# A change to a kernel

A Trainium2 kernel in raw Bass. Each change is traced through the code before it is run; then its result is given, and at the end why.

## The inputs

From the reference program:

~~~python
kernel_name = 'mk_seq_postln_d1_jaxref_r4_0c7530'
_drawn_inputs = setup_inputs
def setup_inputs(seed: int=0):
    np.random.seed(seed)
    _w = jnp.asarray
    def _L0_attn_setup():
        import jax, jax.numpy as jnp
        import numpy as np
        B, T, D = (1, 1024, 256)
        H, KD, VD = (16, 64, 64)
        MIN_THETA, MAX_THETA = (1.0, 10000.0)
        def _sin_cos(t, d, dtype):
            half = d // 2
            p = jnp.arange(half, dtype=dtype) / (half - 1)
            thetas = MIN_THETA * (MAX_THETA / MIN_THETA) ** p
            pos = jnp.arange(t, dtype=dtype)[:, None] / thetas[None, :]
            return (jnp.sin(pos), jnp.cos(pos))
        def _rope(x, sin, cos):
            d = x.shape[-1] // 2
            x_hi, x_lo = (x[..., :d], x[..., d:])
            y_lo = x_lo * cos + x_hi * sin
            y_hi = x_hi * cos - x_lo * sin
            return jnp.concatenate([y_lo, y_hi], axis=-1)
        key = jax.random.key(seed)
        k0, k1, k2 = jax.random.split(key, 3)
        x = jax.random.normal(k0, (B, T, D), dtype=jnp.float32)
        W_in = jax.random.normal(k1, ((2 * KD + VD) * H, D), dtype=jnp.float32) * 0.02
        b_in = jnp.zeros(((2 * KD + VD) * H,), dtype=jnp.float32)
        W_out = jax.random.normal(k2, (D, H * VD), dtype=jnp.float32) * 0.02
        b_out = jnp.zeros((D,), dtype=jnp.float32)
        return {'x': x, 'W_in': W_in, 'b_in': b_in, 'W_out': W_out, 'b_out': b_out}
    _L0_attn_in = _L0_attn_setup()
    def _L0_ffn_setup():
        import jax, jax.numpy as jnp
        import numpy as np
        N_EXPERTS = 16
        TOP_K = int(N_EXPERTS * 0.2)
        EPS = 1e-12
        key = jax.random.key(seed)
        ks = jax.random.split(key, 6)
        B, T, D, H, E = (4, 256, 256, 512, N_EXPERTS)
        x = jax.random.normal(ks[0], (B, T, D), dtype=jnp.float32)
        gate = jax.random.normal(ks[1], (D, E), dtype=jnp.float32)
        W1 = jax.random.normal(ks[2], (E, D, H), dtype=jnp.float32) * (1.0 / np.sqrt(D))
        b1 = jax.random.normal(ks[3], (E, H), dtype=jnp.float32) * 0.02
        W2 = jax.random.normal(ks[4], (E, H, D), dtype=jnp.float32) * (1.0 / np.sqrt(H))
        b2 = jax.random.normal(ks[5], (E, D), dtype=jnp.float32) * 0.02
        return {'x': x, 'gate': gate, 'W1': W1, 'b1': b1, 'W2': W2, 'b2': b2}
    _L0_ffn_in = _L0_ffn_setup()
    _d = {'L0_attn_x': _L0_attn_in['x'], 'L0_attn_W_in': _L0_attn_in['W_in'], 'L0_attn_b_in': _L0_attn_in['b_in'], 'L0_attn_W_out': _L0_attn_in['W_out'], 'L0_attn_b_out': _L0_attn_in['b_out'], 'L0_ffn_gate': _L0_ffn_in['gate'], 'L0_ffn_W1': _L0_ffn_in['W1'], 'L0_ffn_b1': _L0_ffn_in['b1'], 'L0_ffn_W2': _L0_ffn_in['W2'], 'L0_ffn_b2': _L0_ffn_in['b2']}
    _x0 = _d['L0_attn_x']
    _d['L0_attn_x'] = jax.random.normal(jax.random.fold_in(jax.random.key(seed), 1), (4, 1024, 256), dtype=_x0.dtype)
    del _x0
    return _d
def setup_inputs(seed=0):
    import zlib
    import numpy as np
    out = dict(_drawn_inputs(seed))
    spreads = {'L0_attn_b_in': (0.0, 0.1), 'L0_attn_b_out': (0.0, 0.1)}
    factors = {'L0_ffn_b1': 5.124, 'L0_ffn_b2': 3.541}
    for name, (base, spread) in spreads.items():
        noise = np.random.default_rng([zlib.crc32(name.encode()), seed]).standard_normal(out[name].shape)
        drawn = base * np.exp(spread * noise) if base else spread * noise
        out[name] = jnp.asarray(drawn.astype(out[name].dtype))
    for name, factor in factors.items():
        out[name] = (out[name] * factor).astype(out[name].dtype)
    return out
~~~

## The kernel

This version passes the check below. Parts that the changes do not touch are left out, as marked.

~~~python
from contextlib import ExitStack
import numpy as np
import concourse.bass as bass
from concourse import mybir
ALU = mybir.AluOpType
ACT = mybir.ActivationFunctionType
AX_X = mybir.AxisListType.X
F32 = mybir.dt.float32
F32R = mybir.dt.float32r
BF16 = mybir.dt.bfloat16
F16 = mybir.dt.float16
I32 = mybir.dt.int32
U32 = mybir.dt.uint32
P = 128
B, T, D = 4, 1024, 256
H, HD = 16, 64
HALF = HD // 2
NTOK = B * T
TILES = NTOK // P
TB = T // P
DK = D // P
PAIRS = H // 2
STEPS = B * PAIRS
MASKED = -1.0e30
EPS = 1e-5
# ... lines 26 to 34 left out
M5.0+ r2++ G1- r3++ z0 M5.1+ o1- M6.0+ R0 M6.1+ R1 M7.0+ R2 R3 G0 z1 M7.1+ o2- M8.0+ M8.1+ M9.0+ o3- M9.1+ M10.0+
# ... lines 36 to 52 left out
def root_guess(engine, link, variance, value, root, factor):
    link(engine.tensor_scalar(value, variance, EPS, None, ALU.add))
    link(engine.tensor_copy(factor, value.bitcast(I32)))
    link(engine.tensor_scalar(root.bitcast(I32), factor, -0.5, float(0x5F3759DF), ALU.mult, ALU.add))
def root_step(engine, link, value, root, factor):
    link(engine.tensor_tensor(factor, root, root, ALU.mult))
    link(engine.tensor_tensor(factor, factor, value, ALU.mult))
    link(engine.tensor_scalar(factor, factor, -0.5, 1.5, ALU.mult, ALU.add))
    link(engine.tensor_tensor(root, root, factor, ALU.mult))
def token_rows(S, t):
    return (S["x1a"] if t < 2 * TB else S["x1b"])[:, t % (2 * TB), :]
# ... lines 64 to 68 left out
def query_unit(u):
# ... lines 70 to 72 left out
    first = 384 if blk == 4 else 512
    return (blk, 0, first, False) if u % 2 == 0 else (blk, first, (blk + 1) * P - first, True)
ZEROS_FROM, ZERO_PIECES = 12, 11
ZERO_TILES = (TILES + 1) // ZERO_PIECES
# ... lines 77 to 81 left out
def misc_before(event, turn):
    i = [e for e, _ in MISC].index(event)
# ... lines 84 to 91 left out
def attention_phase(nc, A, dram, shared):
# ... lines 93 to 96 left out
    with ExitStack() as ctx:
        def sb(name, shape, dt):
            return ctx.enter_context(nc.sbuf_tensor(name, shape, dt))
        def sem(name):
            return ctx.enter_context(nc.semaphore(name))
        x1 = shared["x1b"]
# ... lines 103 to 125 left out
        bias = sb("bias", [P, 3, PAIRS], F32)
# ... lines 127 to 130 left out
        mv = sb("mv", [P, TB, 2], F32)
        ln = [sb(f"ln_{i}", [P, TB], F32) for i in range(4)]
        mrow = [sb(f"mrow{c}", [8, P], F32R) for c in range(2)]
        b_ps = ctx.enter_context(nc.psum_tensor("b_ps", [P, 2, 512], F32))
        a_ps = ctx.enter_context(nc.psum_tensor("a_ps", [P, 2, 512], F32))
        y_ps = ctx.enter_context(nc.psum_tensor("y_ps", [P, 512], F32))
        g_ps = ctx.enter_context(nc.psum_tensor("g_ps", [P, 2, 512], F32))
        t_ps = ctx.enter_context(nc.psum_tensor("t_ps", [P, 512], F32))
# ... lines 139 to 199 left out
        def turns(turn, order, last=None, end=None):
            for it in range(-2, STEPS + 1):
                turn(it, it % 4, last if last and it == STEPS else end if end and it == STEPS - 1 else order)
# ... lines 203 to 205 left out
        block = ctx.enter_context(nc.Block())
        @block.sync
        def _(sp):
# ... lines 209 to 221 left out
            for half in range(2):
                for qk in range(2):
                    for hh in range(2):
                        src = b_in[qk * 1024:(qk + 1) * 1024].rearrange("(n h f d) -> f h d n", h=2, f=2, d=HALF)[half, hh]
                        o = 32 * (2 * qk + hh)
                        sp.dma_start(bias[o:o + 32, half, :], src,
                                     allow_slow_non_contiguous=True).then_inc(m["bias_in"], 16)
            sp.dma_start(bias[:, 2, :], b_in[2048:3072].rearrange("(n r) -> r n", r=P),
                         allow_slow_non_contiguous=True).then_inc(m["bias_in"], 16)
            for c, t in enumerate((yT, inv)):
# ... lines 232 to 239 left out
            for i, (what, p) in enumerate(W_UNITS):
# ... lines 241 to 256 left out
            def part(rows, c):
                return rows[..., 512 * c:512 * c + 512]
            def put_halves(n, s, c):
# ... lines 260 to 264 left out
                for a, t in enumerate((hi, lo)):
# ... lines 266 to 289 left out
            def put_zeros(i, first, end):
                rows = dram[f"sum{i}"].rearrange("(t p) d -> p t d", p=P)[:, first:end, :]
                sp.dma_start(rows, zeros.broadcast_to([P, end - first, D])).then_inc(shared["sums_in"], 16)
            def put_tile(b, i):
                rows = x1[:, b % 2 * TB + i, :]
                sp.wait_ge(m["normed"], TB * b + i + 1)
                sp.dma_start(xn[b][:, i, :], rows).then_inc(m["x_st"], 16)
                sp.dma_start(first_sum[:, TB * b + i, :], rows).then_inc(m["x_st"], 16)
            def move_tile(b, place, i):
                rows = x1[:, b % 2 * TB + i, :]
                if place == LN_STORE and b < B - 2:
                    put_tile(b, i)
                if place == LN_STORE + 1 and b < B - 2:
                    sp.wait_ge(m["x_st"], 32 * (TB * b + i + 1))
                    sp.dma_start(rows, xv[b + 2][:, i, :]).then_inc(m["x_back"], 16)
            def turn(it, place):
                for i, (e, ahead) in enumerate(SP_ORDER):
# ... lines 307 to 314 left out
                    elif kind == "S":
# ... lines 316 to 349 left out
            put_zeros(0, TILES, TILES + 1)
# ... lines 351 to 358 left out
        def _(pool):
# ... lines 360 to 372 left out
            def link(ins):
                links[0] += 1
                ins.then_inc(m["ln_chain"], 1)
                pool.wait_ge(m["ln_chain"], links[0])
            def roots(b, j):
                value, root, factor, shift = (part[:] for part in ln)
                if j == 0:
                    pool.wait_ge(m["ln_mean"], b + 1)
                    root_guess(nc.gpsimd, link, mv[:, :, 1], value, root, factor)
                else:
                    root_step(nc.gpsimd, link, value, root, factor)
                if j == 3:
                    link(nc.gpsimd.tensor_scalar(factor, mv[:, :, 0], -1.0, None, ALU.mult))
                    nc.gpsimd.tensor_tensor(shift, factor, root, ALU.mult).then_inc(m["ln_ready"], 1)
            def turn(it, phase, order):
                for e, ahead in order:
# ... lines 389 to 392 left out
                    half, cs = q % 2, slice(512 * (q // 2), 512 * (q // 2) + 512)
                    if kind == "p":
                        rows = it % PAIRS - 2
                        if not 0 <= rows < 4:
# ... lines 397 to 400 left out
                        last = it - 1 if rows == 0 else it - 2
                        pool.wait_ge(m["o_done"], 4 * last + rows + 1)
                        two = x1[:, it // PAIRS % 2 * TB + 2 * rows:it // PAIRS % 2 * TB + 2 * rows + 2, :]
                        nc.gpsimd.tensor_tensor(two, two, bout[:].rearrange("p (a d) -> p a d", a=1).broadcast_to([P, 2, D]),
                                                ALU.add).then_inc(m["biased"], 1)
# ... lines 406 to 408 left out
                    elif kind == "a":
# ... lines 410 to 413 left out
                        nc.gpsimd.tensor_tensor(roped[:], rot[:, 0, :], rot[:, 1, :],
                                                ALU.subtract if half else ALU.add).then_inc(m["added"], 1)
# ... lines 416 to 427 left out
                    elif kind == "K":
# ... lines 429 to 435 left out
                        if q == 5:
                            wait_for(pool, m["d_fill"], 2 * n, n - 1)
                            sums, old = acc[:, 1], probs(4)
                        else:
                            pool.wait_ge(m["sum_p"], P_SUMS * n + q - 5)
                            sums = old = acc[:, 1, :, 512 - w:512]
                        nc.gpsimd.tensor_tensor(sums, old, probs(q), ALU.add).then_inc(m["sum_p"], 1)
            turns(turn, POOL_ORDER)
        @block.tensor
        def _(pe):
            pe.wait_ge(m["consts"], 5)
            def transposes(u, blocks):
# ... lines 448 to 451 left out
                for i, block_ in enumerate(blocks):
                    ins = nc.tensor.transpose(setup_bank(u)[:, i * P:(i + 1) * P], block_, ident[:])
                ins.then_inc(m["setup_tr"], 1)
            def x_transposes(first, end):
                for u in range(first, end):
# ... lines 457 to 459 left out
            def late_transposes():
                x_transposes(EARLY - NW, NX)
                pe.wait_ge(m["wo_in"], 16)
                for i, (r, c) in enumerate(WO_UNITS):
# ... lines 464 to 467 left out
            for u, (what, p) in enumerate(W_UNITS):
# ... lines 469 to 489 left out
            def query_scores(s, h, u):
                blk, k0, w, _ = query_unit(u)
# ... lines 492 to 494 left out
            def key_scores(s, h, k):
                half, j, w = key_unit(k)
                out, js, qs = b_ps[:, h, 0:w], slice(j * P, j * P + P), slice(512 * half + 512 - w, 512 * half + 512)
# ... lines 498 to 512 left out
            def turn(it, phase, order):
                for e, ahead in order:
# ... lines 515 to 538 left out
                    elif kind == "F":
                        first = isinstance(n, int) and n < 2
                        if q == 0:
                            wait_for(pe, m["v_taken"], 2 * n, n - 1)
                            if not first:
# ... lines 544 to 546 left out
                        if q < 2 and not first:
                            pe.wait_ge(x_ld[q], 16 * (n // PAIRS + 1))
                        if q == 2 and s == 0 and not first:
# ... lines 550 to 640 left out
        def _(act):
            def high_halves(first, end):
                for u in range(first, end):
# ... lines 644 to 650 left out
            def finish_high_halves():
                high_halves(EARLY, NW + NX)
                for i, (r, c) in enumerate(WO_UNITS):
# ... lines 654 to 658 left out
            def turn(it, phase, order):
                for e, ahead in order:
# ... lines 661 to 707 left out
                    elif kind == "y":
# ... lines 709 to 714 left out
                        nc.scalar.activation(row, row, ACT.Identity, bias=ln[3][:, i:i + 1], scale=ln[1][:, i:i + 1])\
# ... lines 716 to 738 left out
        def _(dve):
            def low_halves(first, end):
                for u in range(first, end):
# ... lines 742 to 748 left out
            def v_bias(p):
                if p == 0:
                    dve.wait_ge(m["wo_ev"], 4)
                    nc.vector.tensor_scalar(vo[:], woT[:, 0, :], bias[:, 2, 0:1], None, ALU.mult)\
                        .then_inc(m["vo_done"], 1)
                else:
                    dve.wait_ge(m["vo_done"], p)
                    nc.vector.scalar_tensor_tensor(out=vo[:], in0=woT[:, p, :], scalar=bias[:, 2, p:p + 1], in1=vo[:],
                                                   op0=ALU.mult, op1=ALU.add).then_inc(m["vo_done"], 1)
            def averages(b, u):
                dve.wait_ge(m["ln_stat"], 4 * b + u + 1)
                for i in (2 * u, 2 * u + 1):
                    ins = nc.vector.bn_aggr(mv[:, i, :], stats[:, i, :])
                return ins
            def moments(b, u):
                dve.wait_ge(m["o_done"], 4 * PAIRS * (b + 1))
                if u == 0:
                    wait_for(dve, m["normed"], TB * b, b - 1)
                for i in (2 * u, 2 * u + 1):
                    ins = nc.vector.bn_stats(stats[:, i, :], x1[:, b % 2 * TB + i, :])
                ins.then_inc(m["ln_stat"], 1)
                if u:
                    averages(b, u - 1)
                if u == 3:
                    averages(b, u).then_inc(m["ln_mean"], 1)
            def turn(it, phase, order):
                for e, ahead in order:
# ... lines 776 to 779 left out
                    if kind == "z":
# ... lines 781 to 783 left out
                        if LN_STATS <= place < LN_STATS + 2:
                            moments(b, 2 * (place - LN_STATS) + q)
                    elif kind == "M":
# ... lines 787 to 790 left out
                        if diagonal:
                            nc.vector.tensor_tensor_reduce(
                                masked[:, h, 0:w], a_ps[:, h, 0:w], causal[:, 512 - w:512], -1.0, -MASKED, ALU.add,
# ... lines 794 to 804 left out
                    elif kind == "r":
# ... lines 806 to 808 left out
                        cs = slice(512 * c, 512 * c + 512)
                        for k, (src, tab) in enumerate(((1, cos), (0, sin)) if half == 0 else ((0, cos), (1, sin))):
                            ins = nc.vector.scalar_tensor_tensor(out=rot[:, k, :], in0=g_ps[:, src, :],
                                                                 scalar=bias[:, src, bass.ds(n % PAIRS, 1)],
                                                                 in1=tab[:, cs], op0=ALU.add, op1=ALU.mult)
# ... lines 814 to 816 left out
                        if n == 2 and q == 0:
                            dve.wait_ge(m["bout_sum"], 1)
                            dve.wait_ge(shared["small_in"], 32)
                            nc.vector.tensor_tensor(bout[:], y_ps[:, 0:D], bout[:], ALU.add).then_inc(m["bout_all"], 1)
                    elif kind == "k":
# ... lines 822 to 825 left out
                        sums = acc[:, 0, :, 512 - w:512]
# ... lines 827 to 829 left out
                        elif q == 1:
                            ins = nc.vector.tensor_tensor(sums, probs(0)[:, :, P:512], probs(1), ALU.add)
                        else:
                            dve.wait_ge(m["sum_d"], D_SUMS * n + q)
                            ins = nc.vector.tensor_tensor(sums, sums, probs(q), ALU.add)
                        ins.then_inc(m["sum_d"], 1)
                    elif kind == "s":
# ... lines 837 to 844 left out
                        sums = acc[:, 1, :, 512 - w:512]
                        nc.vector.tensor_tensor(sums, sums, probs(q), ALU.add).then_inc(m["sum_d"], 1)
                    elif kind == "R":
                        c, i = q // 4, q % 4
                        part = inv[:, c, i * P:(i + 1) * P]
                        if n == STEPS - 1 and c == 1:
                            if i == 0:
                                dve.wait_ge(m["d_fill"], 2 * n + 2)
                            nc.vector.reciprocal(part, b_ps[:, 0, i * P:(i + 1) * P]).then_inc(inv_done[c], 1)
                        else:
                            dve.wait_ge(m["d_taken"], 2 * n + c + 1)
                            nc.vector.reciprocal(part, part).then_inc(inv_done[c], 1)
                    elif kind == "P":
                        dve.wait_ge(inv_done[1], 4 * n + 2 * q + 2)
                        dve.wait_ge(m["y_taken"], 2 * n + 2)
                        cs = slice(2 * P * q, 2 * P * q + 2 * P)
                        nc.vector.tensor_tensor(yT[:, 1, cs], yT[:, 1, cs], inv[:, 1, cs], ALU.mult)\
                            .then_inc(m["g_done"], 1)
                    elif kind == "G":
                        dve.wait_ge(inv_done[q], 4 * (n + 1))
                        dve.wait_ge(m["y_taken"], 2 * n + q + 1)
                        nc.vector.tensor_tensor(yT[:, q, :], yT[:, q, :], inv[:, q, :], ALU.mult)\
                            .then_inc(m["g_done"], 1)
                    elif kind == "o":
                        dve.wait_ge(m["o_fill"], 4 * n + q + 1)
                        wait_for(dve, m["o_done"], 4 * (n - 1) + q + 1, n - 1)
                        dve.wait_ge(m["x_back"], 16 * 2 + 16 * TB * max(n // PAIRS - 1, 0))
                        if n % PAIRS == max(2, q + 1):
                            dve.wait_ge(m["biased"], 4 * (n // PAIRS) + q + 1)
                        first = n // PAIRS % 2 * TB + 2 * q
                        rows = x1[:, first:first + 2, :].rearrange("p t d -> p (t d)")
                        rows_ps = b_ps[:, 1, :] if n == STEPS - 1 and q == 3 else t_ps[:]
                        nc.vector.tensor_tensor(rows, rows_ps, rows, ALU.add).then_inc(m["o_done"], 1)
            low_halves(0, EARLY)
            dve.wait_ge(m["tab_in"], 32)
            dve.wait_ge(m["bias_in"], 16 * 9)
            turns(turn, DVE_ORDER, DVE_LAST, DVE_END)
E_, TOPK, HID = 16, 3, 512
HK = HID // P
XIN = 8
AHEAD = 4
LOAD = 4
LOADS = 8
SUMS = 2
# ... lines 889 to 896 stand in the diff
    src_i, dst_i, etile, ident = (S[k] for k in "src_i dst_i etile ident".split())
    with ExitStack() as ctx:
        def sb(name, shape, dt):
            return ctx.enter_context(nc.sbuf_tensor(name, shape, dt))
        b1row = sb("b1row", [E_, HID], F32)
        tri = sb("tri", [P, P], BF16)
        ones = sb("ones", [P, P], BF16)
        stats = sb("r_stats", [P, TB, 6], F32)
        mv = sb("r_mv", [P, TB, 2], F32)
        r = [sb(f"r_ln_{i}", [P, TB], F32) for i in range(4)]
        HOT = 4
        BATCHES = TOPK * TILES // HOT
        PLACES_HOT = 4
        BLOCKS = TILES // HOT
        LG = 8
        GROUPS = TILES // LG
        GROUP_ORDER = (2, 0, 1, 3)
        UNITS_DONE = (TILES - LG) // 2
        FIRST = GATED // 2
        xtt = sb("xtt", [P, 2, 512], F32)
        prob = sb("gprob", [P, TILES, E_], F32)
        tmp = sb("gtmp", [P, TILES, E_], F32)
        red = sb("red", [P, 2, TILES], F32)
        top = sb("top", [P, TILES, 8], F32)
        topi = sb("topi", [P, TILES, 8], U32)
        topf = sb("topf", [P, TOPK, TILES], F32)
        io16 = sb("io16", [P, E_], F32)
        iot = sb("iot", [P, SLOT_TILES], F32)
        early = sb("early", [P, TOPK + 3, TILES * E_], F32)
        oh = early[:, 0:TOPK, :].rearrange("p k (t e) -> p k t e", e=E_)
        mask = early[:, TOPK, :].rearrange("p (t e) -> p t e", e=E_)
# ... lines 928 to 932 left out
        maskb = sb("gmaskb", [P, TILES, E_], BF16)
        pads = sb("pads", [P, E_, TILES], F32)
# ... lines 935 to 939 left out
        slotf = sb("slotf", [P, TOPK, TILES], F32)
        sloti = sb("sloti", [P, 3, TOPK, TILES], I32)
        row_of = sb("row_of", [P, TOPK * TILES], BF16)
        tile_of = sb("tile_of", [P, TOPK * TILES], BF16)
        part = sb("part", [P, BLOCKS], F32)
        quarter = sb("quarter", [P, HOT], F32)
        minus_row = sb("minus_row", [P, TOPK * TILES], F32)
# ... lines 947 to 953 left out
        tr_ps = ctx.enter_context(nc.psum_tensor("tr_ps", [P, 2, 512], F32))
        lg_ps = ctx.enter_context(nc.psum_tensor("lg_ps", [P, 512], F32))
        b1_ps = ctx.enter_context(nc.psum_tensor("b1_ps", [P, 512], F32))
        pre_ps = ctx.enter_context(nc.psum_tensor("pre_ps", [P, 512], F32))
        all_ps = ctx.enter_context(nc.psum_tensor("all_ps", [P, 512], F32))
        lt_ps = [all_ps, pre_ps]
        lt_sb = [slots, inc]
        bb_ps = ctx.enter_context(nc.psum_tensor("bb_ps", [P, 512], F32))
        x1_in = [ctx.enter_context(nc.semaphore(f"x1_in{b}")) for b in range(2)]
        early_lg = S["early_lg"]
        def logits_of(i):
            return (lg_ps, bb_ps)[i % 2][:].rearrange("p (t e) -> p t e", e=E_)[:, 0:LG, :]
        def tiles_of(i):
            return slice(GROUP_ORDER[i] * LG, GROUP_ORDER[i] * LG + LG)
# ... lines 968 to 970 left out
        m = {k: ctx.enter_context(nc.semaphore(k)) for k in names}
        block = ctx.enter_context(nc.Block())
        def columns(a):
            first = TILES * (a // BLOCKS) + a % BLOCKS
            return slice(first, first + TILES - BLOCKS + 1, BLOCKS)
        @block.sync
        def _(sp):
            xn = dram["xn"][:, E_:E_ + D].rearrange("(b t p) d -> b p t d", b=B, p=P)
            for b in range(2):
                sp.dma_start(S["x1a"][:, b * TB:(b + 1) * TB, :], xn[b]).then_inc(x1_in[b], 16)
# ... lines 981 to 987 left out
            first = dram["sum0"].rearrange("(t p) d -> p t d", p=P)
            sp.dma_start(first[:, 3 * TB:4 * TB, :], S["x1b"][:, TB:2 * TB, :]).then_inc(S["sums_in"], 16)
            sp.wait_ge(m["r_xtr"], UNITS_DONE - FIRST)
            sp.dma_start(S["x1a"][:], A["b2"].rearrange("(a e) d -> a e d", a=1).broadcast_to([P, E_, D]))\
                .then_inc(S["biases_in"], 16)
# ... lines 993 to 996 left out
        def _(pool):
# ... lines 998 to 1004 left out
            for t, pattern, base, mult in ((ioq, [[1, P]], 0, 0), (unused, [[0, SLOT_TILES]], NTOK, 1),
                                           (part, [[P, BLOCKS]], 1, 1), (quarter, [[NTOK // HOT, HOT]], 0, 0)):
                pool.iota(t[:], pattern=pattern, base=base, channel_multiplier=mult,
# ... lines 1008 to 1012 left out
        def _(pe):
# ... lines 1014 to 1037 left out
            UNITS = TILES // 2
            for u in range(FIRST, UNITS):
# ... lines 1040 to 1045 left out
                for i in range(2):
                    for k in range(DK):
                        ins = nc.tensor.transpose(tr_ps[:, u % 2, (2 * i + k) * P:(2 * i + k + 1) * P],
                                                  token_rows(S, GROUP_ORDER[u // 4] * LG + 2 * (u % 4) + i)
# ... lines 1050 to 1081 left out
        def _(act):
# ... lines 1083 to 1094 left out
            def normalize(i):
                row = token_rows(S, TILES - LG + i)
                act.wait_ge(m["r_rs"], 1)
                nc.scalar.activation(row, row, ACT.Identity, bias=r[3][:, i:i + 1], scale=r[1][:, i:i + 1])\
                    .then_inc(m["r_x1"], 1)
            def exponents(g):
                ts = tiles_of(g)
                act.wait_ge(m["r_sub"], g + 1)
                nc.scalar.activation(prob[:, ts], tmp[:, ts], ACT.Exp).then_inc(m["r_exp"], 1)
            for u in range(FIRST, TILES // 2):
                take_transposes(u)
                for i in {7: (0,), 8: (1, 2), 9: (3, 4), 10: (5, 6), 11: (7,)}.get(u, ()):
                    normalize(i)
                if u == UNITS_DONE:
                    act.wait_ge(m["r_x1"], LG)
                    act.dma_start(dram["xn"][:, E_:E_ + D].rearrange("(b t p) d -> b p t d", b=B, p=P)[B - 1], S["x1b"][:, TB:2 * TB, :])\
# ... lines 1111 to 1113 left out
            take_logits(TILES // 4 - 1)
            exponents(GROUPS - 1)
            for a in range(BATCHES):
                s = a % PLACES_HOT
                if a in SHARED:
# ... lines 1119 to 1122 left out
                    nc.scalar.activation(near[:, shared % 2, :], ioq[:], ACT.Square, bias=minus_row[:, last:last + 1])\
# ... lines 1124 to 1127 left out
                nc.scalar.activation(coded[:, s], tile_hot[:, s], ACT.Identity,
                                     scale=part[:, a % BLOCKS:a % BLOCKS + 1]).then_inc(m["r_code"], 1)
                if a in SHARED:
                    act.wait_ge(m["r_near"], shared + 1)
                    nc.scalar.activation(row_hot[:, s, HOT - 1, :], near[:, shared % 2, :], ACT.Relu, scale=-1.0, bias=1.0)\
                        .then_inc(m["r_row_a"], 1)
        @block.vector
        def _(dve):
            chain = [0]
            def link(ins):
                chain[0] += 1
                ins.then_inc(m["r_chain"], 1)
                dve.wait_ge(m["r_chain"], chain[0])
# ... lines 1141 to 1145 left out
            for i in range(LG):
                ins = V.bn_stats(stats[:, i, :], token_rows(S, TILES - LG + i))
            link(ins)
            for i in range(LG):
                ins = V.bn_aggr(mv[:, i, :], stats[:, i, :])
            link(ins)
            value, root, factor, shift = (part_[:] for part_ in r)
            root_guess(V, link, mv[:, :, 1], value, root, factor)
            for _ in range(3):
                root_step(V, link, value, root, factor)
            V.scalar_tensor_tensor(out=shift, in0=mv[:, :, 0], scalar=-1.0, in1=root, op0=ALU.mult,
                                   op1=ALU.mult).then_inc(m["r_rs"], 1)
            def choose(g):
                ts = tiles_of(g)
                kept = GATED if g == 0 else 0
                rows = [early_lg[:, i, :] for i in range(kept)] + [logits_of(g)[:, i, :] for i in range(kept, LG)]
                if kept:
                    dve.wait_ge(S["early_in"], 1)
                    first = slice(ts.start, ts.start + kept)
                    for i in range(kept):
                        ins = V.max(top[:, ts.start + i, :], rows[i])
                    link(ins)
                    V.tensor_tensor(tmp[:, first], early_lg[:], top[:, first, 0:1].broadcast_to([P, kept, E_]), ALU.subtract)
                    for i in range(kept):
                        V.max_index(topi[:, ts.start + i, :], top[:, ts.start + i, :], rows[i])
                dve.wait_ge(m["r_lgt"], 2 * (g + 1) - FIRST // 2)
                for i in range(kept, LG):
                    ins = V.max(top[:, ts.start + i, :], rows[i])
                link(ins)
                rest = slice(ts.start + kept, ts.stop)
                V.tensor_tensor(tmp[:, rest], logits_of(g)[:, kept:LG, :],
                                top[:, rest, 0:1].broadcast_to([P, LG - kept, E_]), ALU.subtract)
                for i in range(kept, LG):
                    ins = V.max_index(topi[:, ts.start + i, :], top[:, ts.start + i, :], rows[i])
                ins.then_inc(m["r_sub"], 1)
                dve.wait_ge(m["r_sub"], g + 1)
                link(V.tensor_copy(topf[:, :, ts], topi[:, ts, 0:TOPK].rearrange("p t k -> p k t")))
                for k in range(TOPK):
                    ins = V.tensor_tensor(oh[:, k, ts], bt(io16[:], LG), bc(topf[:, k, ts], E_), ALU.is_equal)
                link(ins)
                link(V.tensor_tensor(mask[:, ts], oh[:, 0, ts], oh[:, 1, ts], ALU.add))
                V.tensor_tensor(maskb[:, ts], mask[:, ts], oh[:, 2, ts], ALU.add).then_inc(m["r_mask"], 1)
            def weigh(g):
                ts = tiles_of(g)
                some, sums = red[:, 0, ts], red[:, 1, ts]
                dve.wait_ge(m["r_mask"], g + 1)
                dve.wait_ge(m["r_exp"], g + 1)
                link(V.tensor_tensor(tmp[:, ts], prob[:, ts], maskb[:, ts], ALU.mult))
                link(V.tensor_reduce(some, tmp[:, ts], AX_X, ALU.add))
                link(V.reciprocal(sums, some))
                V.tensor_tensor(tmp[:, ts], tmp[:, ts], bc(sums, E_), ALU.mult).then_inc(m["r_gates"], 1)
# ... lines 1197 to 1206 left out
            def begun_experts():
                link(V.tensor_tensor_scan(cnt[:, 3, :], cnt[:, 2, :], pads[:, 0, 0:E_], 0.0, ALU.add, ALU.add))
                link(V.tensor_tensor(cnt[0:E_, 4, :], cnt[0:E_, 3, :], ident[0:E_, 0:E_], ALU.mult))
                link(V.tensor_reduce(cnt[0:E_, 5, 0:1], cnt[0:E_, 4, :], AX_X, ALU.add))
# ... lines 1211 to 1213 left out
            link(V.tensor_reduce(cnt[:, 0, :], all_ps[:].rearrange("p (e t) -> p e t", e=E_), AX_X, ALU.add))
            link(V.tensor_scalar(cnti[:, 0, :], cnt[:, 0, :], float(P - 1), None, ALU.add))
            link(V.tensor_scalar(cnti[:, 1, :], cnti[:, 0, :], 7, None, ALU.logical_shift_right))
            link(V.tensor_copy(cnt[:, 2, :], cnti[:, 1, :]))
            link(V.scalar_tensor_tensor(out=pads[:, 1:E_, 0], in0=cnt[:, 2, 0:E_ - 1], scalar=float(P),
                                        in1=cnt[:, 0, 0:E_ - 1], op0=ALU.mult, op1=ALU.subtract))
            link(V.tensor_tensor_scan(inc, all_ps[:], pads[:].rearrange("p e t -> p (e t)"), 0.0, ALU.add, ALU.add))
            link(V.tensor_tensor(slots, pre_ps[:], inc, ALU.add))
            per_choice = slots.rearrange("p (k e t) -> p k t e", k=1, e=E_).broadcast_to([P, TOPK, TILES, E_])
            link(V.tensor_tensor(oh, oh, per_choice, ALU.mult))
            link(V.tensor_reduce(slotf[:], oh, AX_X, ALU.add))
# ... lines 1225 to 1228 left out
            V.tensor_scalar(minus_row[:], sloti[:, 1].rearrange("p k t -> p (k t)"), -1.0, None, ALU.mult)
            V.tensor_copy(tile_of[:], sloti[:, 2].rearrange("p k t -> p (k t)")).then_inc(m["r_slots"], 1)
            dve.wait_ge(m["r_slots"], 1)
            for a in range(BATCHES):
# ... lines 1233 to 1238 left out
                rows = dve_rows(a)
                by_dve = slice(some.start, some.start + (rows - 1) * BLOCKS + 1, BLOCKS)
                V.tensor_tensor(row_hot[:, s, 0:rows], bt(ioq[:], rows), bc(row_of[:, by_dve], P), ALU.is_equal)\
# ... lines 1242 to 1250 left out
            V.tensor_reduce(value, found.rearrange("p i c -> p c i"), AX_X, ALU.add)
            link(V.scalar_tensor_tensor(out=back, in0=found, scalar=0.5, in1=bc(quarter[:], SLOT_TILES), op0=ALU.is_gt,
                                        op1=ALU.mult))
            V.scalar_tensor_tensor(out=more, in0=value, scalar=0.5, in1=unused[:], op0=ALU.is_lt, op1=ALU.mult)
            link(V.tensor_reduce(which, back.rearrange("p i c -> p c i"), AX_X, ALU.add))
            link(V.scalar_tensor_tensor(out=place, in0=value, scalar=-1.0, in1=which, op0=ALU.add, op1=ALU.add))
            V.tensor_scalar(src_i[:], place, 0.0, None, ALU.max)
            V.scalar_tensor_tensor(out=dst_i[:], in0=place, scalar=0.0, in1=more, op0=ALU.max, op1=ALU.add)
def expert_phase(nc, A, dram, S):
    src_i, dst_i = S["src_i"], S["dst_i"]
    w1, w2, b1T, etile, ident = S["w1"], S["w2"], S["b1T"], S["etile"], S["ident"]
    with ExitStack() as ctx:
        def sb(name, shape, dt):
            return ctx.enter_context(nc.sbuf_tensor(name, shape, dt))
        def psum(name):
            return ctx.enter_context(nc.psum_tensor(name, [P, 2, 512], F32))
        xin = sb("xin", [P, XIN, E_ + D], F32)
        xT = sb("mxT", [P, 2, D], F32)
        w1_now = sb("w1_now", [P, 2, DK, HID], F32)
        hT = sb("hT", [P, 2, HID], F32)
        y = sb("y", [P, 2, D], F32)
        x_ps, h_ps, yo_ps = psum("x_ps"), psum("h_ps"), psum("yo_ps")
        names = "m_xtr m_xT m_w1 m_h m_hT m_y m_biased m_ytaken".split()
        biases = S["x1a"]
        m = {k: ctx.enter_context(nc.semaphore(k)) for k in names}
        xs_ld = [ctx.enter_context(nc.semaphore(f"xs_ld{s}")) for s in range(XIN)]
        ys_st = [ctx.enter_context(nc.semaphore(f"ys_st{s}")) for s in range(2)]
        block = ctx.enter_context(nc.Block())
        LOOPS = SLOT_TILES // XIN - 1
        LAST = XIN * LOOPS
        LEFT = USED_TILES - LAST
        def scattered(s):
            return 16 * ((USED_TILES + 1 - s) // SUMS)
        def done(t):
            return t + 3
        @block.sync
# ... lines 1287 to 1293 stand in the diff
        def _(pool):
            def gather(t):
                pool.indirect_dma_start(
                    out=xin[:, t % XIN, :], out_offset=None, in_=dram["xn"],
                    in_offset=bass.IndirectOffsetOnAxis(ap=src_i[:, t:t + 1], axis=0)).then_inc(xs_ld[t % XIN], 16)
            for t in range(AHEAD):
                gather(t)
            pool.wait_ge(S["sums_in"], 16 * (ZERO_PIECES + 2))
            for t in range(USED_TILES):
                if t + AHEAD < USED_TILES:
                    pool.wait_ge(m["m_xtr"], done(t))
                    gather(t + AHEAD)
                pool.wait_ge(m["m_ytaken"], done(t))
                if t >= SUMS:
                    pool.wait_ge(ys_st[(t - SUMS) % 2], 16 * ((t - SUMS) // 2 + 1))
                pool.indirect_dma_start(
                    out=dram[f"sum{t % SUMS}"], out_offset=bass.IndirectOffsetOnAxis(ap=dst_i[:, t:t + 1], axis=0),
                    in_=y[:, t % 2, :], in_offset=None, compute_op=ALU.add).then_inc(ys_st[t % 2], 16)
            for s in range(2):
                pool.wait_ge(ys_st[s], scattered(s))
        @block.tensor
        def _(pe):
            def expert(t):
                return pe.value_load(etile[0:1, bass.ds(t, 1)], min_val=0, max_val=E_ - 1)
            def turn_x(t, s):
                pe.wait_ge(xs_ld[s], 16 * (t // XIN + 1))
                pe.wait_ge(m["m_xT"], done(t - 2))
                for k in range(DK):
                    ins = nc.tensor.transpose(x_ps[:, s % 2, k * P:(k + 1) * P], xin[:, s, E_ + k * P:E_ + (k + 1) * P],
                                              ident[:])
                ins.then_inc(m["m_xtr"], 1)
# ... lines 1325 to 1360 left out
        def _(act):
# ... lines 1362 to 1365 left out
            def take_y(t, place):
# ... lines 1367 to 1369 left out
                nc.scalar.activation(y[:, s, :], y[:, s, :], ACT.Copy, scale=xin[:, place, bass.ds(e, 1)])\
# ... lines 1371 to 1387 left out
        def _(dve):
# ... lines 1389 to 1393 left out
            def take_hT(t, s):
# ... lines 1395 to 1397 left out
                for c in range(HK):
                    ins = nc.vector.tensor_scalar(hT[:, s, c * P:(c + 1) * P], h_ps[:, s, c * P:(c + 1) * P],
                                                  b1T[:, c, bass.ds(e, 1)], 0.0, ALU.add, ALU.max)
                ins.then_inc(m["m_hT"], 1)
            def add_bias(t, s):
                e = dve.value_load(etile[0:1, bass.ds(t, 1)], min_val=0, max_val=E_ - 1)
                dve.wait_ge(m["m_y"], done(t))
                if not (isinstance(t, int) and t < 2):
                    dve.wait_ge(ys_st[s], 16 * pairs(t))
                nc.vector.tensor_tensor(y[:, s, :], yo_ps[:, s, 0:D],
                                        biases[:, bass.ds(e, 1), :].rearrange("p a d -> p (a d)"), ALU.add)\
                    .then_inc(m["m_biased"], 1)
            def step(t, s, left=XIN):
                if left > 2:
                    fetch_w1(t + 2, s % 2)
                if left > 1:
                    take_hT(t + 1, (s + 1) % 2)
                add_bias(t, s % 2)
            dve.wait_ge(S["biases_in"], 16)
            dve.sem_inc(m["m_hT"], 2)
            dve.sem_inc(m["m_biased"], 2)
            dve.sem_inc(m["m_w1"], 2)
            fetch_w1(0, 0)
            fetch_w1(1, 1)
            take_hT(0, 0)
            for t in range(XIN):
                step(t, t)
            with nc.vector.Fori(1, LOOPS) as it:
                for s in range(XIN):
                    step(it * XIN + s, s)
            for s in range(LEFT):
                step(LAST + s, s, LEFT - s)
def combine_phase(nc, A, dram, S, out):
    HALF_TILES = 2 * TB
    with ExitStack() as ctx:
        def sb(name, shape, dt):
            return ctx.enter_context(nc.sbuf_tensor(name, shape, dt))
# ... lines 1435 to 1443 stand in the diff
        out_v = out.rearrange("b (t p) d -> p (b t) d", p=P)
        def rows(g):
            return slice(LOAD * g, LOAD * (g + 1))
        def sums_of(g):
            return S["x1b"][:, rows(g), :] if g < LOADS // 2 else got0[:, rows(g - LOADS // 2), :]
# ... lines 1449 to 1469 stand in the diff
        @block.gpsimd
        def _(pool):
            for g in range(LOADS):
                pool.wait_ge(S["both_in"][g], 32)
                nc.gpsimd.tensor_tensor(sums_of(g), sums_of(g), got1[:, rows(g), :], ALU.add)\
                    .then_inc(m["c_added"], 1)
        @block.scalar
# ... lines 1477 to 1491 stand in the diff
            V = nc.vector
            def link(ins):
                chain[0] += 1
# ... lines 1495 to 1526 stand in the diff
            return ctx.enter_context(nc.sbuf_tensor(name, shape, dt))
        S = {"vo": sb("vo", [P, D], F32),
             "bout": sb("bout", [P, D], F32), "gate": sb("gate_sb", [P, DK, E_], F32),
             "x1b": sb("x1b", [P, 2 * TB, D], F32), "ident": sb("ident", [P, P], F32),
             "small_in": ctx.enter_context(nc.semaphore("small_in")),
             "sums_in": ctx.enter_context(nc.semaphore("sums_in")),
             "early_lg": sb("early_lg", [P, GATED, E_], F32), "early_in": ctx.enter_context(nc.semaphore("early_in"))}
        attention_phase(nc, A, dram, S)
        S.update(x1a=sb("x1a", [P, 2 * TB, D], F32), src_i=sb("src_i", [P, SLOT_TILES], I32), dst_i=sb("dst_i", [P, SLOT_TILES], I32),
                 etile=sb("etile", [1, SLOT_TILES], I32), biases_in=ctx.enter_context(nc.semaphore("biases_in")))
        S["both_in"] = [ctx.enter_context(nc.semaphore(f"both_in{g}")) for g in range(LOADS)]
        with ExitStack() as inner:
            S["w1"] = inner.enter_context(nc.sbuf_tensor("w1", [P, E_, DK, HID], F32))
            S["w2"] = inner.enter_context(nc.sbuf_tensor("w2", [P, E_, HK, D], F32))
            S["b1T"] = inner.enter_context(nc.sbuf_tensor("b1T", [P, HK, E_], F32))
            routing_phase(nc, A, dram, S)
            expert_phase(nc, A, dram, S)
        combine_phase(nc, A, dram, S, out)
def scratch(nc):
    shapes = {"xsplit": [B, P, 2 * DK * T], "wsplit": [PAIRS + PAIRS // 2, P, 2 * DK * 256], "hilo": [2, 2, P, 2, T], "xn": [NTOK, E_ + D]}
    shapes.update({f"sum{i}": [NTOK + P, D] for i in range(SUMS)})
    return {k: nc.dram_tensor(f"scratch_{k}", v, F32, kind="Internal").ap() for k, v in shapes.items()}
_INS = {'L0_attn_x': 'x', 'L0_attn_W_in': 'W_in', 'L0_attn_b_in': 'b_in', 'L0_attn_W_out': 'W_out',
        'L0_attn_b_out': 'b_out', 'L0_ffn_gate': 'gate', 'L0_ffn_W1': 'W1', 'L0_ffn_b1': 'b1', 'L0_ffn_W2': 'W2',
        'L0_ffn_b2': 'b2'}
def rotary_tables():
    p = np.arange(HALF, dtype=np.float32) / np.float32(HALF - 1)
    thetas = np.float32(10000.0) ** p
    pos = np.arange(T, dtype=np.float32)[:, None] / thetas[None, :]
    scale = np.float32(1.0 / np.sqrt(HD))
    def rows(table):
        return np.ascontiguousarray(np.concatenate([table.T * scale] * 2 + [table.T] * 2, axis=0))
    return rows(np.cos(pos)), rows(np.sin(pos))
# ... lines 1560 to 1575 left out
~~~

## The check

Each version is built for the chip and then run in the instruction-level simulator with its race detector on. The run must end, and the outputs must be finite and agree with the reference within bounds. A version can fail by a data race, a semaphore race, a deadlock, NaN or inf, wrong values, a read of memory that it has not written, or a refusal by the build. The simulator fills memory that was never written with NaN and refuses most reads of bytes that still belong to an earlier tile.

## Change 1, to the kernel above

~~~diff
--- before.py
+++ after.py
@@ -889,8 +889,8 @@
 SLOT_TILES = (NTOK * TOPK + E_ * (P - 1)) // P
 USED_TILES = SLOT_TILES
 SLOT_TILES += -SLOT_TILES % XIN
-PART = 2
-LAST_PART = TILES - LOAD * PART
+PARTS = ((0, 2), (2, 4), (4, 6), (6, 7), (7, 8))
+AHEAD_LOADS = 3
 def routing_phase(nc, A, dram, S):
     bout, gate = S["bout"], S["gate"]
     w1, w2, b1T = S["w1"], S["w2"], S["b1T"]
@@ -1287,7 +1287,9 @@
         def _(sp):
             sums = dram["sum1"].rearrange("(t p) d -> p t d", p=P)
             sp.wait_ge(ys_st[1], scattered(1))
-            sp.dma_start(S["x1b"][:, 0:LOAD, :], sums[:, 0:LOAD, :]).then_inc(S["both_in"][0], 16)
+            for g in range(AHEAD_LOADS):
+                rows = slice(LOAD * g, LOAD * (g + 1))
+                sp.dma_start(S["x1b"][:, rows, :], sums[:, rows, :]).then_inc(S["both_in"][g], 16)
         def pairs(t):
             return t // 2
         @block.gpsimd
@@ -1435,9 +1437,13 @@
         got0 = sb("got0", [P, HALF_TILES, D], F32)
         got1 = sb("got1", [P, TILES, D], F32)
         stats = sb("stats2", [P, TILES, 6], F32)
-        mv = sb("mv2", [P, TILES, 2], F32)
-        r = sb("r2", [P, 5, TILES], F32)
+        small = ctx.enter_context(nc.psum_tensor("small2", [P, 512], F32))
+        mv = small[:, 0:2 * TILES].rearrange("p (t a) -> p t a", a=2)
+        near_ps = small[:, 2 * TILES:3 * TILES]
+        r = sb("r2", [P, 6, TILES], F32)
+        inverse, scales, shifts, _, variance, root_sb = (r[:, i, :] for i in range(6))
         eps = sb("eps2", [P, 1], F32)
+        ACT_TILES = TILES - 5
         names = "c_added c_chain c_eps c_var c_std c_rs c_act c_dve c_stored".split()
         m = {k: ctx.enter_context(nc.semaphore(k)) for k in names}
         block = ctx.enter_context(nc.Block())
@@ -1449,21 +1455,21 @@
         def sum_of(t):
             return S["x1b"][:, t, :] if t < HALF_TILES else got0[:, t - HALF_TILES, :]
         def by_act(t):
-            return t < LAST_PART or t % 4 == 3
+            return t < ACT_TILES
         def normalized(t, act):
             return sum(by_act(i) == act for i in range(t))
         def tiles_of(h):
-            return slice(LOAD * PART * h, LOAD * PART * (h + 1))
+            return slice(LOAD * PARTS[h][0], LOAD * PARTS[h][1])
         @block.sync
         def _(sp):
             sums = [dram[f"sum{i}"].rearrange("(t p) d -> p t d", p=P) for i in range(SUMS)]
             for g in range(LOADS):
-                if g:
+                if g >= AHEAD_LOADS:
                     sp.dma_start(sums_of(g), sums[1][:, rows(g), :]).then_inc(S["both_in"][g], 16)
                 sp.dma_start(got1[:, rows(g), :], sums[0][:, rows(g), :]).then_inc(S["both_in"][g], 16)
             for g in range(LOADS):
                 sp.wait_ge(m["c_act"], normalized(LOAD * (g + 1), True))
-                if g >= LOADS - PART:
+                if LOAD * (g + 1) > ACT_TILES:
                     sp.wait_ge(m["c_dve"], normalized(LOAD * (g + 1), False))
                 sp.dma_start(out_v[:, rows(g), :], got1[:, rows(g), :]).then_inc(m["c_stored"], 16)
             sp.wait_ge(m["c_stored"], 16 * LOADS)
@@ -1477,15 +1483,25 @@
         def _(act):
             act.wait_ge(m["c_eps"], 1)
             nc.scalar.activation(r[:, 3, 0:1], eps[:, 0:1], ACT.Sqrt)
-            for h in range(LOADS // PART):
+            def root(h):
                 act.wait_ge(m["c_var"], h + 1)
-                nc.scalar.activation(r[:, 0, tiles_of(h)], mv[:, tiles_of(h), 1], ACT.Sqrt, bias=eps[:, 0:1])\
+                nc.scalar.activation(root_sb[:, tiles_of(h)], variance[:, tiles_of(h)], ACT.Sqrt, bias=eps[:, 0:1])\
                     .then_inc(m["c_std"], 1)
+            def normalize(h, first, end):
                 act.wait_ge(m["c_rs"], h + 1)
-                for t in range(LOAD * PART * h, LOAD * PART * (h + 1)):
-                    if by_act(t):
-                        nc.scalar.activation(got1[:, t, :], sum_of(t), ACT.Identity, bias=r[:, 4, t:t + 1],
-                                             scale=r[:, 3, t:t + 1]).then_inc(m["c_act"], 1)
+                for t in range(first, end):
+                    nc.scalar.activation(got1[:, t, :], sum_of(t), ACT.Identity, bias=shifts[:, t:t + 1],
+                                         scale=scales[:, t:t + 1]).then_inc(m["c_act"], 1)
+            root(0)
+            normalize(0, 0, 8)
+            root(1)
+            normalize(1, 8, 16)
+            root(2)
+            root(3)
+            normalize(2, 16, 20)
+            root(4)
+            normalize(2, 20, 24)
+            normalize(3, 24, ACT_TILES)
         @block.vector
         def _(dve):
             chain = [0]
@@ -1495,32 +1511,45 @@
                 ins.then_inc(m["c_chain"], 1)
                 dve.wait_ge(m["c_chain"], chain[0])
             def finish(h):
-                root, first, a, rs, shift = (r[:, i, tiles_of(h)] for i in range(5))
+                ts = tiles_of(h)
                 dve.wait_ge(m["c_std"], h + 1)
-                link(V.reciprocal(first, root))
-                link(V.tensor_tensor(a, first, first, ALU.mult))
-                link(V.scalar_tensor_tensor(out=root, in0=mv[:, tiles_of(h), 1], scalar=EPS, in1=a, op0=ALU.add,
+                link(V.reciprocal(inverse[:, ts], root_sb[:, ts]))
+                link(V.scalar_tensor_tensor(out=near_ps[:, ts], in0=mv[:, ts, 1], scalar=EPS, in1=inverse[:, ts], op0=ALU.add,
                                             op1=ALU.mult))
-                link(V.tensor_scalar(a, root, -0.5, 1.5, ALU.mult, ALU.add))
-                link(V.tensor_tensor(rs, first, a, ALU.mult))
-                V.scalar_tensor_tensor(out=shift, in0=mv[:, tiles_of(h), 0], scalar=-1.0, in1=rs, op0=ALU.mult,
+                link(V.tensor_tensor(near_ps[:, ts], near_ps[:, ts], inverse[:, ts], ALU.mult))
+                link(V.tensor_scalar(near_ps[:, ts], near_ps[:, ts], -0.5, 1.5, ALU.mult, ALU.add))
+                link(V.tensor_tensor(scales[:, ts], near_ps[:, ts], inverse[:, ts], ALU.mult))
+                V.scalar_tensor_tensor(out=shifts[:, ts], in0=mv[:, ts, 0], scalar=-1.0, in1=scales[:, ts], op0=ALU.mult,
                                        op1=ALU.mult).then_inc(m["c_rs"], 1)
-            V.memset(eps[:], EPS).then_inc(m["c_eps"], 1)
-            for g in range(LOADS):
+            def moments(g):
                 dve.wait_ge(m["c_added"], g + 1)
                 for t in range(LOAD * g, LOAD * (g + 1)):
                     ins = V.bn_stats(stats[:, t, :], sum_of(t))
                 link(ins)
                 for t in range(LOAD * g, LOAD * (g + 1)):
                     ins = V.bn_aggr(mv[:, t, :], stats[:, t, :])
-                if g % PART == PART - 1:
-                    ins.then_inc(m["c_var"], 1)
-                    finish(g // PART)
-            dve.wait_ge(m["c_rs"], LOADS // PART)
-            for t in range(LAST_PART, TILES):
-                if not by_act(t):
-                    V.tensor_scalar(got1[:, t, :], sum_of(t), r[:, 3, t:t + 1], r[:, 4, t:t + 1], ALU.mult, ALU.add)\
-                        .then_inc(m["c_dve"], 1)
+                closed = [h for h, (_, end) in enumerate(PARTS) if end == g + 1]
+                if closed:
+                    link(ins)
+                    V.tensor_copy(variance[:, tiles_of(closed[0])], mv[:, tiles_of(closed[0]), 1]).then_inc(m["c_var"], 1)
+            V.memset(eps[:], EPS).then_inc(m["c_eps"], 1)
+            moments(0)
+            moments(1)
+            moments(2)
+            finish(0)
+            moments(3)
+            moments(4)
+            finish(1)
+            moments(5)
+            moments(6)
+            finish(2)
+            moments(7)
+            finish(3)
+            finish(4)
+            dve.wait_ge(m["c_rs"], len(PARTS))
+            for t in range(ACT_TILES, TILES):
+                V.tensor_scalar(got1[:, t, :], sum_of(t), scales[:, t:t + 1], shifts[:, t:t + 1], ALU.mult, ALU.add)\
+                    .then_inc(m["c_dve"], 1)
 def post_ln_block(nc, A, dram, out):
     with ExitStack() as ctx:
         def sb(name, shape, dt):
~~~

### Trace

1. Hunks in order.
 - Constants: `PART` and `LAST_PART` give way to `PARTS` (load ranges 0-2, 2-4, 4-6, 6-7, 7-8) and `AHEAD_LOADS = 3`.
 - Expert sync: three loads of `sum1` into `x1b` rows 0:12, on `both_in[0..2]`, instead of one.
 - Combine buffers: `mv` moves to the PSUM tensor `small2`, `near_ps` is new there, `r` grows to six rows, and `ACT_TILES` is 27.
 - Combine helpers and sync: `by_act`, `tiles_of`, the skipped loads and the `c_dve` condition.
 - ACT: explicit `root`/`normalize` sequence on `c_var`, `c_std`, `c_rs`, `c_act`.
 - DVE: `finish`, `moments` and the tail on `c_chain`, `c_var`, `c_rs`, `c_dve`.

2. Constants. TILES = 32, LOAD = 4, LOADS = 8. `tiles_of(h)` gives 0:8, 8:16, 16:24, 24:28, 28:32, which covers all tiles once. Every printed use of the old two names is replaced.

3. Early loads, source side. USED_TILES = 14320 // 128 = 111. `scattered(1)` = 16 * (111 // 2) = 880, and odd t from 1 to 109 is 55 scatters of 16, which is 880. `sp.wait_ge(ys_st[1], scattered(1))` precedes all three DMAs, so every add into `sum1` has landed, rows 4:12 included.

4. Early loads, destination side. Does anything still touch `x1b` rows 4:12 in the expert phase? Printed expert code uses `x1a` as `biases` and never `x1b`. Routing has two reads of rows 8:16: `sp.dma_start(first[:, 3 * TB:4 * TB, :], S["x1b"][:, TB:2 * TB, :]).then_inc(S["sums_in"], 16)` and an ACT store into `dram["xn"]`. For the first, the pool runs `pool.wait_ge(S["sums_in"], 16 * (ZERO_PIECES + 2))` before any scatter, and SP waits for scatters, so that read is done. For the second, the expert phase gathers from `xn` with no wait of its own for the store, so its completion must be met in routing; the line is left out. Rows 4:8 are batch 2 together with rows 0:4, which the passing code already overwrote here; the stores of that batch are left out as well. Nothing printed leaves a reader open.

5. `both_in` counts. For g = 0, 1, 2 the expert phase gives 16, and combine's `if g >= AHEAD_LOADS` skips the second `sum1` load; `got1` gives the other 16. For g = 3..7 both come from combine. The pool waits for 32 each time, the full sum of two DMAs, so no partial count can meet it. `sums_of(1)` is `x1b` rows 4:8 and `sums_of(2)` rows 8:12, where the data went.

6. Space and shapes. SBUF loses 256 bytes per partition from `mv` and gains 128 from `r`. `small2` is [P, 512] fp32, exactly one 2 KiB bank; the expert PSUM tensors belong to a stack already exited. `mv` spans columns 0:64 as [P, 32, 2], `near_ps` columns 64:96: no overlap.

7. PSUM legality. The Trainium skill's PSUM page allows a VectorE instruction one tensor input from PSUM, the second being read as zeros.
 - `in0=mv[:, ts, 1]` ... `in1=inverse[:, ts]`: one.
 - `V.tensor_tensor(near_ps[:, ts], near_ps[:, ts], inverse[:, ts], ALU.mult)`: one.
 - The `tensor_scalar` on `near_ps`: one.
 - `scales` from `near_ps` and `inverse`: one.
 - `shifts` from `mv` and `scales`: one.
 - `bn_aggr` reads SBUF `stats` and writes fp32; the `variance` copy has one PSUM input.
 All PSUM writes are fp32.

8. Can two engines meet in this bank? The same page makes any two of TensorE, ScalarE and VectorE collide in one bank and quadrant. ACT's root reads `variance[:, tiles_of(h)]` and writes `root_sb`, both rows of SBUF `r`; its normalize reads `shifts` and `scales`, also in `r`. Only DVE names `small2`. The copy into `variance` is exactly what keeps ACT out.

9. Rows of `r`: inverse 0, scales 1, shifts 2, unused 3, variance 4, root 5. ACT's first `Sqrt` writes `r[:, 3, 0:1]`, now the unused row, after `c_eps`. No clash.

10. DVE read-after-write. In `moments`, the last `bn_stats` is linked before `bn_aggr`. For g = 0 nothing closes, so its `bn_aggr` is unlinked; g = 1 links its `bn_stats` and then `link(ins)` on its last `bn_aggr`, both later in the strict FIFO, before the copy. For g = 6, `closed` = [3], likewise linked. Each instruction takes one increment. In `finish`, `inverse`, all three `near_ps` writes and `scales` are linked before their readers. Its first instruction waits on `c_std`, which follows the copy through `c_var`, so `mv` is settled also. `finish(1)` after `moments(4)` reads columns of tiles 8:16 only, closed at g = 3; the unlinked aggregates of g = 4 are elsewhere.

11. Semaphore walk for deadlock.
 - DVE moments 0, 1 give `c_var` 1; ACT root(0) gives `c_std` 1; DVE, after moments(2), finish(0) gives `c_rs` 1; ACT normalizes tiles 0-7.
 - moments(3) gives `c_var` 2; root(1) gives `c_std` 2; after moments(4), finish(1) gives `c_rs` 2; ACT does 8-15.
 - moments 5 and 6 give `c_var` 3 and 4, both before finish(2) waits; root(2) and root(3) give `c_std` 3 and 4; finish(2) gives `c_rs` 3; ACT does 16-19.
 - moments(7) gives `c_var` 5 without needing ACT; finish(3) has `c_std` 4 already; root(4) follows tile 19 and gives `c_std` 5; finish(4) gives `c_rs` 5.
 - ACT ends with 20-23 and 24-26, the latter under `c_rs` 4, which covers 24:28.
 No cycle appears.

12. Does `c_rs` cover both factors? It sits on the `shifts` write, and `scales` was linked before it. The DVE tail waits for `len(PARTS)` = 5, then uses tiles 27-31.

13. Overwriting `got1`. ACT writes tile t after the `c_rs` of its part, which follows `dve.wait_ge(m["c_added"], g + 1)` for the whole part; the pool's read of `got1` is therefore over. The DVE tail follows `c_added` 8.

14. Stores. `normalized(4(g+1), True)` is 4, 8, ..., 24, then 27 and 27; ACT increments 8+8+4+4+3 = 27. `c_dve` is awaited for g = 6 (28 > 27) with 1, and g = 7 with 5; DVE gives 5. Since g = 6 includes tile 27 from DVE, the new condition matters and holds.

15. Values. `near_ps` becomes (var + eps) * inv, then * inv, then 1.5 - 0.5x, then times `inverse`: one Newton step on 1/sqrt, the former formula with its products regrouped. `shifts` is -mean * scale. These agree with the old result up to rounding.

16. Weighing. No printed line shows a fault. The riskiest new access is the early load over `x1b` rows 8:12; for the `sum0` store it is closed by the pool's `sums_in` wait ahead of the scatters, while the `xn` store's wait stands in omitted lines. The PSUM move stays on one engine. A pass is expected.

Verdict before the run: it passes the check (chance of passing: 88 in 100).

### Result

The version passed the check. It also gave the right result on a Trainium2 chip.

## Why change 1 passed

A near version failed with a data race:

~~~text
PsumBankConflict: PSUM bank conflict (core 0): DVE WRITE(small2) and the earlier Activation WRITE(small2) both use PSUM bank 0, partitions 0-31, and nothing orders them: the earlier instruction is Activation instruction #1589 and engine DVE is only synchronized with Activation instructions through #1587.
Prior Instruction I-26853 : ACT Activation wait:S[c_var]>=1 out=[dt.float32@small2_set+64:[[512, 128], [1, 8]]] in=[dt.float32@small2_set+1:[[512, 128], [2, 8]], dt.float32@eps2_set:[[1, 128], [1, 1]], 1, 0] func=ActivationFunctionType.Sqrt  update:S[c_std]++1
[cut]
~~~

From that version to this one:

~~~diff
--- before.py
+++ after.py
@@ -1440,7 +1440,7 @@
         small = ctx.enter_context(nc.psum_tensor("small2", [P, 512], F32))
         mv = small[:, 0:2 * TILES].rearrange("p (t a) -> p t a", a=2)
-        root_ps, near_ps = (small[:, TILES * i:TILES * (i + 1)] for i in (2, 3))
-        r = sb("r2", [P, 4, TILES], F32)
-        inverse, scales, shifts = (r[:, i, :] for i in range(3))
+        near_ps = small[:, 2 * TILES:3 * TILES]
+        r = sb("r2", [P, 6, TILES], F32)
+        inverse, scales, shifts, _, variance, root_sb = (r[:, i, :] for i in range(6))
         eps = sb("eps2", [P, 1], F32)
         ACT_TILES = TILES - 5
@@ -1486,5 +1486,5 @@
             def root(h):
                 act.wait_ge(m["c_var"], h + 1)
-                nc.scalar.activation(root_ps[:, tiles_of(h)], mv[:, tiles_of(h), 1], ACT.Sqrt, bias=eps[:, 0:1])\
+                nc.scalar.activation(root_sb[:, tiles_of(h)], variance[:, tiles_of(h)], ACT.Sqrt, bias=eps[:, 0:1])\
                     .then_inc(m["c_std"], 1)
             def normalize(h, first, end):
@@ -1514,5 +1514,5 @@
                 ts = tiles_of(h)
                 dve.wait_ge(m["c_std"], h + 1)
-                link(V.reciprocal(inverse[:, ts], root_ps[:, ts]))
+                link(V.reciprocal(inverse[:, ts], root_sb[:, ts]))
                 link(V.scalar_tensor_tensor(out=near_ps[:, ts], in0=mv[:, ts, 1], scalar=EPS, in1=inverse[:, ts], op0=ALU.add,
                                             op1=ALU.mult))
@@ -1529,6 +1529,8 @@
                 for t in range(LOAD * g, LOAD * (g + 1)):
                     ins = V.bn_aggr(mv[:, t, :], stats[:, t, :])
-                if g in [end - 1 for _, end in PARTS]:
-                    ins.then_inc(m["c_var"], 1)
+                closed = [h for h, (_, end) in enumerate(PARTS) if end == g + 1]
+                if closed:
+                    link(ins)
+                    V.tensor_copy(variance[:, tiles_of(closed[0])], mv[:, tiles_of(closed[0]), 1]).then_inc(m["c_var"], 1)
             V.memset(eps[:], EPS).then_inc(m["c_eps"], 1)
             moments(0)
~~~

The place most likely to break is the new PSUM tensor `small2`, one 2 KiB bank. DVE keeps writing it: after `moments(1)` it goes straight to `moments(2)`, whose `bn_aggr` writes `mv`, and nothing there waits for ACT's `root(0)`. The first wait for ACT is `dve.wait_ge(m["c_std"], h + 1)` inside `finish(0)`. The PSUM page decides the case: ScalarE and VectorE may not use one bank and quadrant at once, even at different addresses, and the message applies that rule.

In the near version the square root read `mv[:, tiles_of(h), 1]` and wrote `root_ps`, both in `small2`. The message shows that ACT instruction, waiting for `c_var>=1`, against a DVE write to bank 0. The DVE instruction is cut from the message; it is likely a `bn_aggr` of `moments(2)`.

Here `V.tensor_copy(variance[:, tiles_of(closed[0])], mv[:, tiles_of(closed[0]), 1])` carries the variances to SBUF before `c_var` rises, and ACT writes `root_sb`, also SBUF. Only DVE then names `small2`, so its run-ahead meets no second engine. The extra `link(ins)` orders the copy after the `bn_aggr` writes, and each `near_ps` write is linked before its reader.

The trace in hindsight. The forecast was right. Step 8 decided it: ACT's operands all lie outside `small2`, and "The copy into `variance` is exactly what keeps ACT out" names the very line that the near version lacked.

Step 4 is false at "Routing has two reads of rows 8:16". Routing also reads those rows through `token_rows(S, TILES - LG + i)`, tiles 24 to 31, in `V.bn_stats` and in `normalize`, which writes them too, and the PE transposes read them. All stand in routing, so the outcome does not change.

Step 4 left the wait for the `xn` store to omitted lines; the run reports no race there.

To carry over. When statistics move into a PSUM bank that VectorE writes ahead of ScalarE, check that no ScalarE operand lies in that bank and quadrant, whatever the columns, unless a wait separates every pair of accesses.
